# A change to a kernel

A Trainium2 kernel in raw Bass. Each change is traced through the code before it is run; then its result is given, and at the end why.

## The inputs

The reference program's inputs, by name, type and shape:

~~~text
x: float32 [8, 512, 256]
cond_1024: float32 [8, 256]
mask_BxS_bk1: bool [8, 512]
L0_cond_Wq: float32 [256, 256]
L0_cond_bq: float32 [256]
L0_cond_Wk: float32 [256, 256]
L0_cond_bk: float32 [256]
L0_cond_Wv: float32 [256, 256]
L0_cond_bv: float32 [256]
L0_cond_Wo: float32 [256, 256]
L0_cond_bo: float32 [256]
L0_cond_Wln1: float32 [256, 512]
L0_cond_bln1: float32 [512]
L0_cond_Wln2: float32 [256, 512]
L0_cond_bln2: float32 [512]
L0_cond_W1: float32 [256, 1024]
L0_cond_b1: float32 [1024]
L0_cond_W2: float32 [1024, 256]
L0_cond_b2: float32 [256]
L1_cond_W_mod: float32 [256, 1536]
L1_cond_b_mod: float32 [1536]
L1_cond_W_qkv: float32 [256, 3072]
L1_cond_W_out: float32 [1024, 256]
L1_cond_b_out: float32 [256]
L1_cond_W1: float32 [256, 1024]
L1_cond_b1: float32 [1024]
L1_cond_W2: float32 [1024, 256]
L1_cond_b2: float32 [256]
L2_cond_qkv_w: float32 [768, 256]
L2_cond_qkv_b: float32 [768]
L2_cond_proj_w: float32 [256, 256]
L2_cond_proj_b: float32 [256]
L2_cond_fc1_w: float32 [1024, 256]
L2_cond_fc1_b: float32 [1024]
L2_cond_fc2_w: float32 [256, 1024]
L2_cond_fc2_b: float32 [256]
L2_cond_ada_w: float32 [1536, 256]
L2_cond_ada_b: float32 [1536]
L3_cond_norm1_w: float32 [256]
L3_cond_norm1_b: float32 [256]
L3_cond_norm2_w: float32 [256]
L3_cond_norm2_b: float32 [256]
L3_cond_adaln1_W: float32 [256, 768]
L3_cond_adaln1_b: float32 [768]
L3_cond_adaln2_W: float32 [256, 768]
L3_cond_adaln2_b: float32 [768]
L3_cond_in_proj_W: float32 [256, 1024]
L3_cond_conv_w: float32 [512, 1, 4]
L3_cond_conv_b: float32 [512]
L3_cond_x_proj_W: float32 [512, 80]
L3_cond_dt_proj_W: float32 [16, 512]
L3_cond_dt_proj_b: float32 [512]
L3_cond_A_log: float32 [512, 32]
L3_cond_Dp: float32 [512]
L3_cond_out_proj_W: float32 [512, 256]
L3_cond_w1: float32 [256, 384]
L3_cond_w2: float32 [256, 384]
L3_cond_w3: float32 [384, 256]
~~~

## The kernel

This version passes the check below. Parts that the changes do not touch are left out, as marked.

~~~python
import concourse.bass as bass
from concourse import mybir
import math
from contextlib import ExitStack
from dataclasses import dataclass
FP32 = mybir.dt.float32
FP32R = mybir.dt.float32r
BF16 = mybir.dt.bfloat16
U8 = mybir.dt.uint8
ALU = mybir.AluOpType
ACT = mybir.ActivationFunctionType
AX = mybir.AxisListType
P = 128
B, T, D = 8, 512, 256
TT = T // P
DC = D // P
H = 16
GH = 4
NG = H // GH
MLP = 4 * D
MC = MLP // P
# ... lines 22 to 24 left out
HD = 16
# ... lines 26 to 32 left out
NJ = 2
HB = P // NJ
DTL = NS
TAPS = 4
HID = (int(2 / 3 * 2 * D) + 63) // 64 * 64
HC = HID // P
MOD0, MOD1, MOD2, MOD3 = 0, 4 * DC, 10 * DC, 16 * DC
# ... lines 40 to 49 left out
    def at(self, name, n):
        return self.of[name], self.batch * self.each.get(name, 0) + n
# ... lines 52 to 101 left out
    def transpose(self, nc, pe, ident, c, to):
        if c == 0:
            pe.wait_ge(*self.S.at("xn", TT))
        for t in range(TT):
            last = nc.tensor.transpose(to[:, t * P:(t + 1) * P], self.xn[:, t, c * P:(c + 1) * P], ident[:, :])
        last.then_inc(self.S["hT_filled"], 1)
# ... lines 108 to 122 left out
        self.S, self.ident, self.half, self.eps = S, ident, half, eps
        self.st = sb("ln_stats", [P, 2, TT, 6], FP32)
        self.mv = sb("ln_mean_var", [P, 2, TT, 2], FP32)
        self.ve = sb("ln_var_eps", [P, 2, TT], FP32)
        self.rs = sb("ln_rstd", [P, 2, TT], FP32)
        self.xn = sb("ln_xn", [P, TT, D], FP32)
# ... lines 129 to 132 left out
        S = self.S
# ... lines 134 to 139 left out
        S = self.S
# ... lines 141 to 147 left out
        S = self.S
# ... lines 149 to 152 left out
        nc.gpsimd.tensor_tensor(self.rs[:, n, :], self.ve[:, n, :], self.half[:, :], ALU.pow).then_inc(S["rstd"], 1)
    def tensor(self, nc, pe, n, banks):
        S = self.S
# ... lines 156 to 162 left out
        S = self.S
# ... lines 164 to 169 left out
        self.norm, self.x, self.mod, self.hT = norm, consts["x"], consts["mod"], hT
        self.mod0, self.n_mod, self.scale, self.shift = mod0, n_mod, scale, shift
        self.cur = sb("cur_ahead", [P, n_mod], FP32)
# ... lines 173 to 205 left out
        self.S, self.mod, self.columns = S, mod, columns
        self.rows = sb("gate_rows", [P, len(columns), D], FP32)
        self.dram = nc.dram_tensor(f"{tag}_gates_dram", (B, len(columns), D), FP32, kind="Internal").ap()
    def columns_out(self, sp):
        for k, column in enumerate(self.columns):
            for c in range(DC):
                sp.dma_start(self.dram[:, k, c * P:(c + 1) * P].rearrange("b p -> p b"),
                             self.mod[:, :, column + c],
                             allow_slow_non_contiguous=True).then_inc(self.S["gate_out"], 16)
# ... lines 215 to 220 left out
def residual(nc, dve, S, banks, bias, gate, tmp, x_b, n, filled):
    steps = (bias is not None) + (gate is not None) + 1
    for k in range(2):
        done = 2 * steps * n + steps * k
        dve.wait_ge(*S.at(filled, k + 1))
        y = banks[k] if len(banks[k].shape) == 3 else banks[k].rearrange("p (t n) -> p t n", t=2)
        over = lambda row: row.unsqueeze(1).broadcast_to([P, 2, D])
        rows = [(row, op) for row, op in ((bias, ALU.add), (gate, ALU.mult)) if row is not None]
        for n_row, (row, op) in enumerate(rows):
            nc.vector.tensor_tensor(tmp[:, k, :, :], tmp[:, k, :, :] if n_row else y, over(row), op)\
                .then_inc(S["res"], 1)
            dve.wait_ge(*S.at("res", done + n_row + 1))
        x = x_b[:, 2 * k:2 * k + 2, :]
        nc.vector.tensor_tensor(x, x, tmp[:, k, :, :], ALU.add).then_inc(S["res"], 1)
    dve.wait_ge(*S.at("res", 2 * steps * (n + 1)))
AHEAD_AT = 5
def mlp_tensor(nc, pe, S, banks, hT, w1, w2, g, norm, ahead=None):
# ... lines 238 to 264 left out
class Modulation:
    FIRST, REST = range(0, MOD1), range(MOD1, MODS)
    def __init__(self, nc, consts, io, sb, banks):
        self.nc, self.io, self.c = nc, io, consts
        self.mod, self.ident, self.ones = consts["mod"], consts["ident"], consts["ones"]
        self.w = sb("mod_w", [P, DC, MODS * P], FP32)
        self.bias = sb("mod_bias", [P, MODS], FP32)
# ... lines 272 to 284 left out
        cols = slice((self.FIRST, self.REST)[n].start * P, (self.FIRST, self.REST)[n].stop * P)
# ... lines 286 to 317 left out
    def silu(self, act):
# ... lines 319 to 369 left out
def narrow_attention_layer(nc, consts, io, tag, mod0, eps, masked, pool_of, regions):
    ident, ones, mod = consts["ident"], consts["ones"], consts["mod"]
# ... lines 372 to 375 left out
    if masked:
        scale1, shift1, gate1, scale2, shift2, gate2 = DC, 0, 2 * DC, 4 * DC, 3 * DC, 5 * DC
    else:
        scale1, shift1, gate1, scale2, shift2, gate2 = 0, DC, None, 2 * DC, 3 * DC, None
# ... lines 380 to 384 left out
    SLOTS = 3 * GH
# ... lines 386 to 391 left out
    RES_STEPS = 3 if gated else 2
# ... lines 393 to 398 left out
    if True:
# ... lines 400 to 402 left out
        w1 = sb("w1", [P, DC, MLP], FP32)
        w2 = sb("w2", [P, MC, D], FP32)
# ... lines 405 to 407 left out
        cur = sb("cur", [P, n_mod], FP32)
# ... lines 409 to 420 left out
        tmp = sb("res_tmp", [P, 2, 2, D], FP32)
        pm = sb("q_valid", [P, T], FP32) if masked else None
        scratch = nc.dram_tensor(f"{tag}_parts_dram", (DC, 2, P, SPLIT, T), BF16, kind="Internal").ap()
        psum = consts["psum"]
        bank = [psum[:, n, :] for n in range(8)]
# ... lines 426 to 434 left out
        S = Semaphores(pool_of, LN_SEMS + [
            "load", "ones", "ones_in", "zeroed", "late", "cur", "gate_out", "gate_rows", "qk_filled", "v_filled", "qk", "part1", "rest", "part2",
            "part3", "v", "parts_out0", "parts_out1", "parts_out2", "parts_out3", "stacks0", "stacks1", "valid_in",
            "mask_in", "max_filled", "max_taken", "maxT_filled", "max_part1", "max_part2", "max_rows", "st_filled",
            "exp", "av", "oT", "sum_filled", "rec", "rec_rep", "head_filled", "oT_norm", "y_filled", "res", "up_filled", "gelu",
            "down_filled", "mlp_out", "mlp_res"], {
# ... lines 441 to 449 left out
        norm = Norm(sb, S, ident, consts["half"], eps)
        hT, hT_mlp = sb("hT", [P, DC, T], FP32), sb("hT_mlp", [P, DC, T], FP32)
        ahead = NormAhead(norm, consts, sb, hT, mod0, n_mod, scale1, shift1)
        gates = Gates(nc, tag, sb, S, mod, [mod0 + gate1, mod0 + gate2]) if gated else None
# ... lines 454 to 460 left out
        def late_sync(sp):
            for to, of in ((w1, "w1"), (w2, "w2")):
                sp.dma_start(to[:, :, :], io[tag + of].rearrange("(c p) n -> p c n", p=P)).then_inc(S["late"], 16)
            for to, of in ((bo, "bo"), (b2, "b2")):
                sp.dma_start(to[:, :], io[tag + of].unsqueeze(0).broadcast_to([P, D])).then_inc(S["late"], 16)
            sp.dma_start(b1[:, :], io[tag + "b1"]).then_inc(S["late"], 16)
            if gated:
                gates.columns_out(sp)
            sp.wait_ge(*S.at("zeroed", 1))
            wo_v = io[tag + "wo"].rearrange("(g j d) n -> j d g n", j=GH, d=HD)
            for j in range(GH):
                sp.dma_start(wo[j * 2 * HD:j * 2 * HD + HD, :, :], wo_v[j]).then_inc(S["late"], 16)
# ... lines 473 to 654 left out
        first = First(
            S=S, load=load, sync=first_sync, rstd=lambda pool: norm.gpsimd(nc, pool, 0),
            stats=lambda dve: ahead.stats(nc, dve, 0, 0), scaled=lambda dve: ahead.scaled(nc, dve, 0, 0),
            xn=norm.xn, hT=hT, cur=ahead.cur, scale=scale1, shift=shift1,
# ... lines 659 to 725 left out
        def mlp_residual(pool, x_b):
            over = lambda row: row.unsqueeze(1).broadcast_to([P, 2, D])
            for k in range(2):
                done = RES_STEPS * k - 2 * RES_STEPS
                half, x_half = tmp[:, k, :, :], x_b[:, 2 * k:2 * k + 2, :]
                pool.wait_ge(*S.at("mlp_out", k - 1))
                nc.gpsimd.tensor_tensor(half, half, over(b2[:, :]), ALU.add).then_inc(S["mlp_res"], 1)
                pool.wait_ge(*S.at("mlp_res", done + 1))
                if gated:
                    nc.gpsimd.tensor_tensor(half, half, over(gates.rows[:, 1, :]), ALU.mult).then_inc(S["mlp_res"], 1)
                    pool.wait_ge(*S.at("mlp_res", done + 2))
                nc.gpsimd.tensor_tensor(x_half, x_half, half, ALU.add).then_inc(S["mlp_res"], 1)
        def sync_batch(sp, b, F):
            more, more2, x_b = about(b)
# ... lines 740 to 757 left out
        def gpsimd_batch(pool, b, F):
            more, more2, x_b = about(b)
# ... lines 760 to 774 left out
        def vector_batch(dve, b, F):
            more, more2, x_b = about(b)
# ... lines 777 to 794 left out
                    nc.vector.tensor_copy(cur[:, :], mod[:, b, mod0:mod0 + n_mod]).then_inc(S["cur"], 1)
# ... lines 796 to 852 left out
        def scalar_batch(act, b, F):
            more, more2, x_b = about(b)
# ... lines 855 to 857 left out
            for n in range(0, TILES, 2):
# ... lines 859 to 861 left out
                nc.scalar.activation(probs[:, n % SLOTS:n % SLOTS + 2, :], pair(n), ACT.Exp,
                                     scale=float(HD) ** -0.5).then_inc(S["exp"], 1)
# ... lines 864 to 882 left out
            for j in range(MC):
# ... lines 884 to 889 left out
                nc.scalar.activation(g[:, j, :], bank[UP_BANKS[j % 4]],
                                     ACT.Gelu_apprx_tanh if masked else ACT.Gelu,
                                     bias=b1[:, j:j + 1]).then_inc(S["gelu"], 1)
# ... lines 893 to 903 left out
        def tensor_batch(pe, b, F):
            more, more2, x_b = about(b)
            def slot_free(pe, slot):
                of = slot - len(LATE_RING)
                rows = sum(rows_slot(gg) < of for gg in range(1, NG))
# ... lines 909 to 949 left out
            def spread(gg):
# ... lines 951 to 953 left out
                for t in range(TT):
                    rows = rec_rep[:, gg, t, :, :].rearrange("p j r -> p (j r)")
# ... lines 956 to 1087 left out
def wide_attention_layer(nc, consts, io, tag, mod0, eps, pool_of, regions):
    ident, ones, mod, x = consts["ident"], consts["ones"], consts["mod"], consts["x"]
    shift1, scale1, gate1, shift2, scale2, gate2 = (k * DC for k in range(6))
    n_mod = 6 * DC
    PAIRS = H // 2
    UNITS = PAIRS * TT
# ... lines 1094 to 1096 left out
    SLOTS = 4
# ... lines 1098 to 1104 left out
    RES_STEPS = 3
    if True:
# ... lines 1107 to 1109 left out
        w1 = sb("w1", [P, DC, MLP], FP32)
        w2 = sb("w2", [P, MC, D], FP32)
        bo, b2 = (sb(n, [P, D], FP32) for n in ("bo", "b2"))
        b1 = sb("b1", [P, MC], FP32)
        cur = sb("cur", [P, n_mod], FP32)
# ... lines 1115 to 1121 left out
        tmp = sb("res_tmp", [P, 2, 2, D], FP32)
        psum = consts["psum"]
        bank = [psum[:, n, :] for n in range(8)]
        S = Semaphores(pool_of, LN_SEMS + [
            "load", "late", "cur", "gate_out", "gate_rows", "proj_filled", "proj", "st_filled", "neg_max", "exp", "rec",
            "normed", "tr_filled0", "tr_filled1", "probs_T0", "probs_T1", "av", "oT", "y_filled", "res", "up_filled",
            "gelu", "down_filled"], {
            "cur_ahead": 1, "stats": 2 * TT, "aggr": 2 * TT, "var_eps": 2, "rstd": 2, "xn": 2 * TT, "hT_filled": 2 * DC,
            "hT": 2 * DC, "cur": 1, "gate_rows": 16, "proj_filled": PROJ, "proj": PROJ,
# ... lines 1131 to 1133 left out
        norm = Norm(sb, S, ident, consts["half"], eps)
        hT, hT_mlp = sb("hT", [P, DC, T], FP32), sb("hT_mlp", [P, DC, T], FP32)
        ahead = NormAhead(norm, consts, sb, hT, mod0, n_mod, scale1, shift1)
        gates = Gates(nc, tag, sb, S, mod, [mod0 + gate1, mod0 + gate2])
# ... lines 1138 to 1143 left out
        def late_sync(sp):
            for to, of in ((wo, "wo"), (w1, "w1"), (w2, "w2")):
                sp.dma_start(to[:, :, :], io[tag + of].rearrange("(c p) n -> p c n", p=P)).then_inc(S["late"], 16)
            for to, of in ((bo, "bo"), (b2, "b2")):
                sp.dma_start(to[:, :], io[tag + of].unsqueeze(0).broadcast_to([P, D])).then_inc(S["late"], 16)
            sp.dma_start(b1[:, :], io[tag + "b1"]).then_inc(S["late"], 16)
        def project(pair, which, to):
            cols = slice(pair * P, (pair + 1) * P)
# ... lines 1152 to 1163 left out
        def projected(pair, which, of):
# ... lines 1165 to 1169 left out
            else:
                half = slice(pair % 2 * 2, pair % 2 * 2 + 2)
# ... lines 1172 to 1183 left out
        def exponential(u):
            for j in range(2):
                nc.scalar.activation(probs[:, u % SLOTS, j, :], bank[QK + 2 * (u % 2) + j], ACT.Exp,
                                     bias=neg_max[:, u % SLOTS, j:j + 1],
# ... lines 1188 to 1225 left out
        first = First(
            S=S, load=load, sync=nothing, rstd=lambda pool: norm.gpsimd(nc, pool, 0),
            stats=lambda dve: ahead.stats(nc, dve, 0, 0), scaled=lambda dve: ahead.scaled(nc, dve, 0, 0),
            xn=norm.xn, hT=hT, cur=ahead.cur, scale=scale1, shift=shift1, gpsimd=first_gpsimd,
# ... lines 1230 to 1236 left out
        def sync_batch(sp, b, F):
            more, n_mlp, x_b = about(b)
# ... lines 1239 to 1241 left out
            if S.batch:
                sp.wait_ge(*S.at("res", 0))
# ... lines 1244 to 1249 left out
        def gpsimd_batch(pool, b, F):
            more, n_mlp, x_b = about(b)
# ... lines 1252 to 1263 left out
            if F:
                pool.wait_ge(*S.at("oT", PAIRS))
                pool.wait_ge(*S.at("rstd", n_mlp + 1))
                F.gpsimd(pool)
                F.gpsimd_second(pool)
        def vector_batch(dve, b, F):
            more, n_mlp, x_b = about(b)
            nc.vector.tensor_copy(cur[:, :], mod[:, bass.ds(b, 1), mod0:mod0 + n_mod]
                                  .rearrange("p b m -> p (b m)")).then_inc(S["cur"], 1)
# ... lines 1273 to 1299 left out
            dve.wait_ge(*S.at("gate_rows", 16))
# ... lines 1301 to 1316 left out
        def scalar_batch(act, b, F):
            more, n_mlp, x_b = about(b)
# ... lines 1319 to 1327 left out
            for u in range(UNITS):
# ... lines 1329 to 1341 left out
                if u in AHEAD_AT_UNIT and more:
                    c = AHEAD_AT_UNIT.index(u)
                    act.wait_ge(*S.at("cur_ahead", 1))
                    act.wait_ge(*S.at("hT_filled", c + 1))
                    nc.scalar.activation(hT[:, c, :], bank[PROJ_BANK], ACT.Identity,
                                         bias=ahead.cur[:, shift1 + c:shift1 + c + 1],
                                         scale=ahead.cur[:, scale1 + c:scale1 + c + 1]).then_inc(S["hT"], 1)
# ... lines 1349 to 1355 left out
            act.wait_ge(*S.at("cur", 1))
# ... lines 1357 to 1361 left out
            for j in range(MC):
                if j == 1 and F:
                    F.scalar_gelu(act)
                act.wait_ge(*S.at("up_filled", j + 1))
                nc.scalar.activation(g[:, j, :], bank[UP_BANKS[j % 4]], ACT.Gelu,
                                     bias=b1[:, j:j + 1]).then_inc(S["gelu"], 1)
# ... lines 1368 to 1374 left out
        def tensor_batch(pe, b, F):
            more, n_mlp, x_b = about(b)
# ... lines 1377 to 1411 left out
            def project_ahead(u):
# ... lines 1413 to 1415 left out
                elif S.batch:
                    pe.wait_ge(*S.at("res", 1 - RES_STEPS))
                project(pair_of(m), m % 3, bank[PROJ_BANK])
            def rows_ahead(u):
# ... lines 1420 to 1426 left out
                if u in AHEAD_AT_UNIT and more:
                    c = AHEAD_AT_UNIT.index(u)
                    if c == 0:
                        pe.wait_ge(*S.at("proj", IN_LOOP))
                        pe.wait_ge(*S.at("xn", TT))
# ... lines 1432 to 1436 left out
                    last.then_inc(S["hT_filled"], 1)
# ... lines 1438 to 1467 left out
            for t in range(TT):
                last = project_out(t, range(PAIRS - 1, PAIRS))
                if t % 2:
                    last.then_inc(S["y_filled"], 1)
# ... lines 1472 to 1486 left out
            for j in range(MC):
# ... lines 1488 to 1492 left out
                last.then_inc(S["up_filled"], 1)
                if j == LEAD_AT_UP and more:
                    pe.wait_ge(*S.at("proj", IN_LOOP + 2))
                    pe.wait_ge(*S.at("res", 2 * 3))
# ... lines 1497 to 1508 left out
            for t in range(TT):
                for j in range(MC):
                    last = nc.tensor.matmul(bank[6 + t // 2][:, (t % 2) * D:(t % 2 + 1) * D],
                                            g[:, j, t * P:(t + 1) * P], w2[:, j, :],
                                            start=(j == 0), stop=(j == MC - 1))
                    if t % 2 and j == MC - 1:
                        last.then_inc(S["down_filled"], 1)
# ... lines 1516 to 1520 left out
        def body(following):
            for part in (range(JOINED), range(JOINED, B)):
                F = following if part.stop == B else None
# ... lines 1524 to 1543 left out
                            scalar_batch(act, b, F)
                    @block.tensor
                    def _(pe):
                        for b in part:
                            S.batch = b - part.start
                            tensor_batch(pe, b, F)
# ... lines 1550 to 1556 stand in the diff
    PAD = TAPS - 1
    GROUPS = NS // NJ
    UNITS = 2 * GROUPS * IC
    OPS = TT * NJ
    DECAYS, HS, HCS, CS = 3, 3, 4, 4
    PAIRS_AHEAD = 6
    RES_STEPS = 2
    ADDED_AT = tuple(range(4 * IC, 8 * IC, IC))
# ... lines 1565 to 1571 stand in the diff
    CUR_AFTER = UNITS // 4
    SKEW = 2
    ROWS = DTL + 2 * NS
    dt_rows = (slice(0, DTL), slice(2 * NS, 2 * NS + DTL))
    c_rows = (slice(DTL, DTL + NS), slice(0, NS))
    b_rows = (slice(DTL + NS, DTL + 2 * NS), slice(NS, 2 * NS))
    x_cols = (slice(0, ROWS), slice(DTL, DTL + ROWS))
    half = lambda k: slice(HB * k, HB * (k + 1))
# ... lines 1580 to 1582 left out
    if True:
        sb = Arena(nc, tag, regions)
# ... lines 1585 to 1588 left out
        w1, w2 = sb("w1", [P, DC, HID], FP32), sb("w2", [P, DC, HID], FP32)
        w3 = sb("w3", [P, HC, D], FP32)
# ... lines 1591 to 1594 left out
        cur = sb("cur", [P, n_mod], FP32)
# ... lines 1596 to 1602 left out
        S = Semaphores(pool_of, LN_SEMS + [
            "zeroed", "load", "load_a", "a_neg", "gather", "late", "cur", "gate_out", "gate_rows", "pads", "in_filled", "in_taken", "tap0", "taps", "xs",
            "dc_filled", "dc", "bT_filled", "bT", "c_out", "dt_filled", "dt", "y_first", "y_init", "dtx",
            "dtxT_filled", "dtxT", "zero", "c_rep", "dtxB", "dtxB_pool", "decay", "bx_filled", "scan",
            "hc", "hc_last", "norm_bias", "mlp_add", "y_sum", "y_added", "gated", "y_filled", "res", "up_filled", "silu", "prod",
            "down_filled"], {
            "cur_ahead": 1, "stats": 2 * TT, "aggr": 2 * TT, "var_eps": 2, "rstd": 2, "xn": 2 * TT, "hT_filled": 2 * DC,
# ... lines 1610 to 1619 left out
        psum = consts["psum"]
        bank = [psum[:, n, :] for n in range(8)]
# ... lines 1622 to 1629 left out
        norm = Norm(sb, S, ident, consts["half"], eps)
        hT = sb("hT", [P, DC, T], FP32)
        ahead = NormAhead(norm, consts, sb, hT, mod0, n_mod, scale1, shift1)
        dc = sb("dt_and_c", [ROWS, 2, T], FP32)
        gates = Gates(nc, tag, sb, S, mod, [mod0 + gate1, mod0 + gate2])
        hT_mlp = sb("hT_mlp", [P, DC, T], FP32)
        tmp = sb("res_tmp", [P, 2, 2, D], FP32)
        hid = sb("hid", [P, HC, T], FP32)
# ... lines 1638 to 1645 left out
        hc = sb("hc", [P, HCS, 2, T], FP32)
        mlp_tmp = hc[:, HCS - 1, :, :].rearrange("p s (t n) -> p s t n", n=D)
# ... lines 1648 to 1662 left out
        def late_sync(sp):
            for to, of in ((wout, "wout"), (w1, "w1"), (w2, "w2"), (w3, "w3")):
                sp.dma_start(to[:, :, :], io[tag + of].rearrange("(c p) n -> p c n", p=P)).then_inc(S["late"], 16)
        def gather_columns(dve):
            for k in range(2):
                nc.vector.tensor_copy(gather[half(k), :], ident[half(k), half(k)]).then_inc(S["gather"], 1)
        def negative_a(act):
# ... lines 1670 to 1672 left out
            nc.scalar.activation(a_neg[:, :, :, :], a_neg[:, :, :, :], ACT.Copy, scale=-1.0).then_inc(S["a_neg"], 1)
            act.wait_ge(*S.at("a_neg", 2))
        def scale_pair(q):
            k, c = q // IC, q % IC
            w, g, _ = split(k * IC)
            for op in (2 * c, 2 * c + 1)[0:NJ - pool_ops(k) if c == IC - 1 else NJ]:
                t, j = op // NJ, op % NJ
                nc.scalar.activation(dtx_B[:, (k + 1) % 2, t, :, j, :],
                                     dtx_T[:, w, t, :].rearrange("p (b d) -> p b d", d=HB), ACT.Copy,
                                     scale=b_T[:, w, t, NJ * g + j:NJ * g + j + 1]).then_inc(S["dtxB"], 1)
        def scale_last(k, ops):
            w, g, _ = split(k * IC)
            t = TT - 1
            for j in ops:
                nc.gpsimd.tensor_scalar(dtx_B[:, (k + 1) % 2, t, :, j, :],
                                        dtx_T[:, w, t, :].rearrange("p (b d) -> p b d", d=HB),
                                        b_T[:, w, t, NJ * g + j:NJ * g + j + 1], 1.0,
                                        ALU.mult, ALU.mult).then_inc(S["dtxB_pool"], 1)
        def decay_unit(i):
            w, g, c = split(i)
            for s in range(2):
                nc.scalar.activation(decay[:, i % DECAYS, s, 1:T], dt_rep[:, w, c, s, 1:T], ACT.Exp,
                                     scale=a_neg[:, g, c, s:s + 1]).then_inc(S["decay"], 1)
        def c_of(i):
            return c_rep[:, i // IC % CS, :].unsqueeze(1).broadcast_to([P, 2, T])
        def fill_bx(i):
            k, c = i // IC, i % IC
            for s in range(2):
                for t in range(TT):
                    last = nc.tensor.transpose(
                        bx_psum(i)[:, s, t * P:(t + 1) * P],
                        dtx_B[:, (k + 1) % 2, t, 2 * c + s, :, :].rearrange("p j d -> p (j d)"), ident[:, :])
            last.then_inc(S["bx_filled"], 1)
        def between_sync(sp):
# ... lines 1707 to 1709 left out
            for c in range(IC):
                sp.wait_ge(*S.at("dt", c + 1))
                for s in range(2):
                    for j in range(NJ):
                        sp.dma_start(dt_rep[half(j), :, c, s, :], dt_all[half(s), c, :, :]).then_inc(s_dt_rep[c], 16)
            sp.wait_ge(*S.at("c_out", 32))
        def pads(pool):
# ... lines 1717 to 1723 stand in the diff
            if end:
                norm.gpsimd(nc, pool, 1 if begin else 0)
            if begin:
                pool.wait_ge(*S.at("taps", 2 * (TAPS - 1) * IC))
                nc.gpsimd.memset(decay[:, :, :, 0:1], 0.0).then_inc(S["zero"], 1)
# ... lines 1729 to 1733 left out
        def convolve(dve):
            dve.wait_ge(*S.at("pads", 2))
            for c in range(IC):
                for j in range(1, TAPS):
                    for w in range(2):
# ... lines 1739 to 1743 left out
                        nc.vector.scalar_tensor_tensor(xs[:, c, w, :], src, cw[:, c, j:j + 1], xs[:, c, w, :],
                                                       ALU.mult, ALU.add).then_inc(S["taps"], 1)
        def between_vector(dve, x_end, nxt, gate):
            end, begin = x_end is not None, nxt < B
            if end:
                for c in range(IC):
# ... lines 1750 to 1755 stand in the diff
                nc.vector.scalar_tensor_tensor(y[:, c, :], xs[:, c, 1, ::-1], dp[:, c:c + 1], y[:, c, :],
                                               ALU.mult, ALU.add).then_inc(S["y_init"], 1)
            if end:
                dve.wait_ge(*S.at("gate_rows", 16))
                residual(nc, dve, S, [psum[:, 4, :], psum[:, 5, :]], None, gates.rows[:, 0, :], tmp, x_end, 0,
                         "y_filled")
                norm.stats(nc, dve, x_end, 1 if begin else 0)
# ... lines 1763 to 1765 left out
            if end:
                norm.scaled(nc, dve, x_end, 1 if begin else 0)
            if begin:
                for c in range(IC // 2, IC):
                    y_init(c)
                for c in range(IC):
                    dve.wait_ge(*S.at("dt", c + 1))
                    dve.wait_ge(*S.at("y_init", c + 1))
                    nc.vector.tensor_tensor(xs[:, c, :, :], dt_all[:, c, :, :], xs[:, c, :, :],
                                            ALU.mult).then_inc(S["dtx"], 1)
            if end:
                for j in range(HC):
# ... lines 1778 to 1785 stand in the diff
                act.wait_ge(*S.at("in_filled", c + 1))
                nc.scalar.activation(xp[:, c, PAD:PAD + T], bank[banks[c]], ACT.Copy).then_inc(S["in_taken"], 1)
                act.wait_ge(*S.at("in_taken", c + 1))
                for w in range(2):
                    src = xp[:, c, 0:T] if w == 0 else xp[:, c, T + 2 * PAD - 1:2 * PAD - 1:-1]
                    nc.scalar.activation(xs[:, c, w, :], src, ACT.Identity, bias=cb[:, c:c + 1],
                                         scale=cw[:, c, 0:1]).then_inc(S["tap0"], 1)
        def between_scalar(act, end, begin, nxt):
            if begin and end:
                act.wait_ge(*S.at("cur_ahead", 1))
                ahead.scalar(nc, act, 0, bank[0:DC])
                act.wait_ge(*S.at("cur", 1))
                act.wait_ge(*S.at("hc", UNITS - 1))
# ... lines 1799 to 1807 stand in the diff
            def silu_x(c):
                for w in range(2):
                    act.wait_ge(*S.at("taps", 2 * ((TAPS - 1) * c + TAPS - 2) + w + 1))
                    nc.scalar.activation(xs[:, c, w, :], xs[:, c, w, :], ACT.Silu).then_inc(S["xs"], 1)
            def y_first(c):
                act.wait_ge(*S.at("xs", 2 * (c + 1)))
                if end:
                    act.wait_ge(*S.at("gated", c + 1))
                nc.scalar.activation(y[:, c, :], xs[:, c, 0, :], ACT.Copy,
                                     scale=dp[:, c:c + 1]).then_inc(S["y_first"], 1)
            def softplus(c):
                act.wait_ge(*S.at("dt_filled", c + 1))
                nc.scalar.activation(dt_all[:, c, :, :], dt_banks(c), ACT.Softplus, bias=dtb[:, c:c + 1])\
# ... lines 1821 to 1827 left out
            def silu_up(j):
                act.wait_ge(*S.at("up_filled", j + 1))
                nc.scalar.activation(hid[:, j, :], bank[UP_BANKS[j][0]], ACT.Silu).then_inc(S["silu"], 1)
# ... lines 1831 to 1866 left out
            if end:
                for j in range(1, HC):
# ... lines 1869 to 1882 left out
        def between_tensor(pe, end, begin):
            if end:
                pe.wait_ge(*S.at("gated", IC))
                for t in range(TT):
                    for c in range(IC):
                        last = nc.tensor.matmul(bank[4 + t // 2][:, (t % 2) * D:(t % 2 + 1) * D],
                                                sz[:, c, t * P:(t + 1) * P], wout[:, c, :],
# ... lines 1890 to 1895 stand in the diff
                    last = nc.tensor.matmul(bank[DC_BANKS[w]][0:ROWS, :], xpw[:, c, x_cols[w]], xs[:, c, w, :],
                                            start=(c == 0), stop=(c == IC - 1))
                    if c == IC - 1:
                        last.then_inc(S["dc_filled"], 1)
            def project_dt(c):
# ... lines 1901 to 1905 left out
                if c == 2 and end:
                    pe.wait_ge(*S.at("res", 2 * 2))
# ... lines 1908 to 1913 left out
            def fill_dtx_T(c):
# ... lines 1915 to 1917 left out
                for w in range(2):
                    if c:
                        pe.wait_ge(*S.at("dtxT", 2 * (c - 1) + w + 1))
                    for t in range(TT):
                        last = nc.tensor.transpose(bank[w][:, t * P:(t + 1) * P], xs[:, c, w, t * P:(t + 1) * P],
                                                   ident[:, :])
# ... lines 1924 to 1929 left out
            def project_up(j):
# ... lines 1931 to 1938 left out
                last.then_inc(S["up_filled"], 1)
# ... lines 1940 to 1966 left out
            if end:
# ... lines 1968 to 1971 left out
                pe.wait_ge(*S.at("prod", HC))
                if begin:
                    first_fill(1)
                for t in range(TT):
                    for j in range(HC):
                        last = nc.tensor.matmul(bank[6 + t // 2][:, (t % 2) * D:(t % 2 + 1) * D],
                                                hid[:, j, t * P:(t + 1) * P], w3[:, j, :],
                                                start=(j == 0), stop=(j == HC - 1))
                    if t % 2:
                        last.then_inc(S["down_filled"], 1)
# ... lines 1982 to 2002 left out
        first = First(
            S=S, load=load, sync=first_sync, rstd=lambda pool: norm.gpsimd(nc, pool, 0),
            stats=lambda dve: ahead.stats(nc, dve, 0, 0), scaled=lambda dve: ahead.scaled(nc, dve, 0, 0),
            xn=norm.xn, hT=hT, cur=ahead.cur, scale=scale1, shift=shift1,
            gpsimd_begin=zero_gpsimd, gpsimd_heads=pads, gpsimd=lambda pool: between_gpsimd(pool, False, True),
            tensor_project=first_tensor_project, tensor_end=lambda pe: between_tensor(pe, False, True),
            vector_down=convolve, vector_end=first_vector_end,
# ... lines 2010 to 2017 stand in the diff
                sp.wait_ge(*S.at("dtxT_filled", 0))
            for k in range(UNITS // IC):
# ... lines 2020 to 2040 stand in the diff
                k = i // IC + 1
                if i % IC == (1 if k == 1 else 0) and k < UNITS // IC:
                    if k >= 2:
                        pool.wait_ge(*S.at("bx_filled", IC * (k - 1) - FILLED))
                    elif S.batch:
                        pool.wait_ge(*S.at("down_filled", 0))
# ... lines 2047 to 2054 left out
                if i in (HCS - 2, HCS - 1) and S.batch:
                    k = i - (HCS - 2)
                    x_half = x[:, b - 1, 2 * k:2 * k + 2, :]
                    pool.wait_ge(*S.at("res", k - 1))
                    nc.gpsimd.tensor_tensor(x_half, x_half, mlp_tmp[:, k, :, :], ALU.add).then_inc(S["mlp_add"], 1)
# ... lines 2060 to 2063 left out
                nc.gpsimd.tensor_tensor(hc[:, i % HCS, :, :], h[:, i % HS, :, :], c_of(i),
                                        ALU.mult).then_inc(S["hc"], 1)
                if i == STATS_AFTER and begin:
                    pool.wait_ge(*S.at("aggr", TT))
                    nc.gpsimd.tensor_scalar(mid_ve[:, :], mid_mv[:, :, 1], eps, None, ALU.add).then_inc(S["var_eps"], 1)
                    pool.wait_ge(*S.at("var_eps", 1))
                    nc.gpsimd.tensor_tensor(mid_rs[:, :], mid_ve[:, :], consts["half"][:, :],
                                            ALU.pow).then_inc(S["rstd"], 1)
                if i == BIAS_AFTER and begin:
                    pool.wait_ge(*S.at("rstd", 1))
                    nc.gpsimd.tensor_scalar(mid_ve[:, :], mid_mv[:, :, 0], -1.0, None, ALU.mult)\
                        .then_inc(S["norm_bias"], 1)
                    pool.wait_ge(*S.at("norm_bias", 1))
                    nc.gpsimd.tensor_tensor(mid_bias[:, :], mid_ve[:, :], mid_rs[:, :], ALU.mult)\
                        .then_inc(S["norm_bias"], 1)
                if i == CUR_AFTER:
                    nc.gpsimd.tensor_copy(cur[:, :], mod[:, b, mod0:mod0 + n_mod]).then_inc(S["cur"], 1)
# ... lines 2081 to 2084 left out
        def vector_batch(dve, b):
            begin, x_of_b = about(b)
            def scan_unit(i):
# ... lines 2088 to 2093 left out
                if i >= HS:
                    dve.wait_ge(*S.at("hc", i - HS + 1))
                both = lambda part: part.rearrange("p s t -> p (s t)")
                nc.vector.tensor_tensor_scan(both(h[:, i % HS, :, :]), both(decay[:, i % DECAYS, :, :]),
                                             both(bx_psum(i)), 0.0, ALU.mult, ALU.add).then_inc(S["scan"], 1)
            def gate(c):
                dve.wait_ge(*S.at("y_sum", UNITS - IC + c + 1))
                nc.vector.tensor_tensor(sz[:, c, :], y_psum[:, c, :], sz[:, c, :], ALU.mult).then_inc(S["gated"], 1)
            for i in range(UNITS):
                scan_unit(i)
                w, g, c = split(i)
                if i in RESIDUAL_AFTER and S.batch:
                    k = RESIDUAL_AFTER.index(i)
                    dve.wait_ge(s_dt_rep[IC - 1], dt_rep_of(b))
                    dve.wait_ge(*S.at("down_filled", k - 1))
                    nc.vector.tensor_tensor(mlp_tmp[:, k, :, :], bank[6 + k].rearrange("p (t n) -> p t n", t=2),
                                            gates.rows[:, 1, :].unsqueeze(1).broadcast_to([P, 2, D]),
                                            ALU.mult).then_inc(S["res"], 1)
                if i == STATS_AFTER and begin:
                    for t in range(TT):
                        nc.vector.bn_stats(mid_st[:, t, :], x[:, b + 1, t, :]).then_inc(S["stats"], 1)
                    dve.wait_ge(*S.at("stats", TT))
                    for t in range(TT):
                        nc.vector.bn_aggr(mid_mv[:, t, :], mid_st[:, t, :]).then_inc(S["aggr"], 1)
                if i == UNITS - 1:
# ... lines 2119 to 2121 left out
                    nc.vector.tensor_tensor(hc[:, i % HCS, :, :], h[:, i % HS, :, :], c_of(i),
                                            ALU.mult).then_inc(S["hc_last"], 1)
            between_vector(dve, x_of_b, b + 1, gate)
        def scalar_batch(act, b):
            begin, x_of_b = about(b)
            def scales(q):
# ... lines 2128 to 2130 left out
                if k == 1 and c == 2 and S.batch:
                    act.wait_ge(*S.at("down_filled", 0))
# ... lines 2133 to 2141 left out
            for i in range(UNITS):
# ... lines 2143 to 2146 left out
                if i == SCALED_AFTER and begin:
                    act.wait_ge(*S.at("norm_bias", 2))
                    act.wait_ge(*S.at("bx_filled", UNITS - IC - FILLED))
                    for t in range(TT):
                        nc.scalar.activation(norm.xn[:, t, :], x[:, b + 1, t, :], ACT.Identity,
                                             bias=mid_bias[:, t:t + 1], scale=mid_rs[:, t:t + 1]).then_inc(S["xn"], 1)
            between_scalar(act, True, begin, b + 1)
        def tensor_batch(pe, b):
# ... lines 2155 to 2163 left out
            def y_sum(i):
                w, g, c = split(i)
                if i in (IC - 2, IC - 1) and S.batch:
                    pe.wait_ge(*S.at("res", i - (IC - 1)))
                if i == UNITS - 1:
                    pe.wait_ge(*S.at("hc_last", 1))
                else:
                    pe.wait_ge(*S.at("hc", i + 1))
# ... lines 2172 to 2176 left out
            def y_add(c):
                if S.batch:
                    pe.wait_ge(*S.at("y_init", c + 1 - IC))
                nc.tensor.matmul(y_psum[:, c, :], ident[:, :], y[:, c, :], start=False, stop=False)                    .then_inc(S["y_added"], 1)
# ... lines 2181 to 2273 left out
BODY_SEMS = 60
# ... lines 2275 to 2288 left out
REGIONS2 = [
# ... lines 2290 to 2298 left out
    (213472, 219648, "ln_stats ln_mean_var ln_var_eps ln_rstd cur gate_diag gate_rows b2 b1 rec"),
    (219648, 227840, "qk"),
]
REGIONS3 = [
    (51744, 81440, "silu_z y w1 w2 w3 wout"),
# ... lines 2304 to 2310 left out
    (159424, 180128, "dtx_T b_T gate_rows a_neg gather dtb dp cur mid_stats mid_mean_var mid_var_eps mid_rstd mid_bias"),
    (180128, 196512, "hc"),
    (180128, 196512, "dt"),
    (196544, 229312, "dtx_B"),
    (196544, 212928, "hT_mlp res_tmp hid"),
# ... lines 2316 to 2319 left out
def program(nc, io, out):
    for name, dt, rows in (("valid", FP32, B), ("valid16", BF16, B), ("bar16", BF16, B), ("ones16", BF16, 1)):
        io[name] = nc.dram_tensor(f"{name}_dram", (rows, T), dt, kind="Internal").ap()
    with ExitStack() as ctx:
        sb = lambda n, s, d: ctx.enter_context(nc.sbuf_tensor(n, s, d))
        consts = {"x": sb("x_sb", [P, B, TT, D], FP32), "ident": sb("ident", [P, P], FP32),
                  "ones": sb("ones", [P, P], FP32), "mod": sb("mod", [P, B, MODS], FP32),
                  "half": sb("minus_half", [P, TT], FP32)}
        pools = [[ctx.enter_context(nc.semaphore(f"body{k}_{n}")) for n in range(BODY_SEMS)] for k in range(2)]
        consts["all_sems"] = range(pools[0][0].num, pools[1][-1].num + 1)
        consts["psum"] = ctx.enter_context(nc.psum_tensor("psum", [P, 8, T], FP32))
        first0, alone0, body0 = narrow_attention_layer(nc, consts, io, "l0_", MOD0, 1e-5, False, pools[0], REGIONS0)
        first1, body1 = wide_attention_layer(nc, consts, io, "l1_", MOD1, 1e-5, pools[1], REGIONS1)
        first2, alone2, body2 = narrow_attention_layer(nc, consts, io, "l2_", MOD2, 1e-6, True, pools[0], REGIONS2)
# ... lines 2334 to 2340 stand in the diff
        body1(first2)
        body2(first3)
        body3()
# ... lines 2344 to 2351 stand in the diff
    from concourse.bass_utils import run_bass_kernel_spmd
    nc = bacc.Bacc("TRN2", target_bir_lowering=False, num_devices=1)
    given = {k: np.asarray(v) for k, v in inputs.items()}
    arrays, io = {}, {}
    for name, lay in _INPUTS.items():
        a = np.ascontiguousarray(lay(given))
        arrays[f"in_{name}"] = a
        io[name] = nc.dram_tensor(f"in_{name}", a.shape, mybir.dt.from_np(a.dtype), kind="ExternalInput").ap()
    out = nc.dram_tensor("out_x", (B, T, D), FP32, kind="ExternalOutput").ap()
# ... lines 2361 to 2363 left out
~~~

## The check

Each version is built for the chip and then run in the instruction-level simulator with its race detector on. The run must end, and the outputs must be finite and agree with the reference within bounds. A version can fail by a data race, a semaphore race, a deadlock, NaN or inf, wrong values, a read of memory that it has not written, or a refusal by the build. The simulator fills memory that was never written with NaN and refuses most reads of bytes that still belong to an earlier tile.

## Change 1, to the kernel above

~~~diff
--- before.py
+++ after.py
@@ -1550,7 +1550,7 @@
                 S.batch = 0
                 nc.all_engine_barrier(sems_to_clear=consts["all_sems"] if F else S.range)
         return first, body
-def mamba_layer(nc, consts, io, tag, mod0, eps, store, pool_of, regions):
+def mamba_layer(nc, consts, io, tag, mod0, eps, store, store_half, pool_of, regions):
     ident, ones, mod, x = consts["ident"], consts["ones"], consts["mod"], consts["x"]
     shift1, scale1, gate1, shift2, scale2, gate2 = (k * DC for k in range(6))
     n_mod = 6 * DC
@@ -1565,7 +1565,7 @@
     pool_ops = lambda k: 1 + k % 2
     scaled = lambda groups: sum(OPS - pool_ops(k % GROUPS) for k in range(1, groups + 1))
     pool_scaled = lambda groups: sum(pool_ops(k % GROUPS) for k in range(1, groups + 1))
-    RESIDUAL_AFTER, STORE_AT = (1, 2), 3
+    RESIDUAL_AFTER, STORE_AT, ROWS_FIRST_AT = (1, 2), 3, 10
     FILLED = 2
     DECAYED = DECAYS - 1
     STATS_AFTER, BIAS_AFTER, COLUMNS_AFTER, SCALED_AFTER = UNITS // 2, UNITS // 2 + 4, UNITS - 4, UNITS - 4
@@ -1717,7 +1717,104 @@
             nc.gpsimd.memset(xp[:, :, 0:PAD], 0.0).then_inc(S["pads"], 1)
             pool.wait_ge(*S.at("pads", 1))
             nc.gpsimd.memset(xp[:, :, PAD + T:], 0.0).then_inc(S["pads"], 1)
+        rows = lambda k: slice(2 * k, 2 * k + 2)
+        cols = lambda k: slice(2 * k * P, (2 * k + 2) * P)
+        TAIL_UP = ((2, 3), (6, 7), (4, 5))
+        def tail_gpsimd(pool):
+            for k in range(2):
+                pool.wait_ge(*S.at("aggr", 2 * (k + 1)))
+                nc.gpsimd.tensor_scalar(norm.ve[:, 0, rows(k)], norm.mv[:, 0, rows(k), 1], eps, None, ALU.add)\
+                    .then_inc(S["var_eps"], 1)
+                pool.wait_ge(*S.at("var_eps", k + 1))
+                nc.gpsimd.tensor_tensor(norm.rs[:, 0, rows(k)], norm.ve[:, 0, rows(k)], consts["half"][:, rows(k)],
+                                        ALU.pow).then_inc(S["rstd"], 1)
+        def tail_vector(dve, x_end):
+            dve.wait_ge(*S.at("gate_rows", 16))
+            for k in range(2):
+                dve.wait_ge(*S.at("y_filled", k + 1))
+                nc.vector.tensor_tensor(tmp[:, k, :, :], bank[4 + k].rearrange("p (t n) -> p t n", t=2),
+                                        gates.rows[:, 0, :].unsqueeze(1).broadcast_to([P, 2, D]),
+                                        ALU.mult).then_inc(S["res"], 1)
+                dve.wait_ge(*S.at("res", RES_STEPS * k + 1))
+                nc.vector.tensor_tensor(x_end[:, rows(k), :], x_end[:, rows(k), :], tmp[:, k, :, :],
+                                        ALU.add).then_inc(S["res"], 1)
+                dve.wait_ge(*S.at("res", RES_STEPS * (k + 1)))
+                for t in (2 * k, 2 * k + 1):
+                    nc.vector.bn_stats(norm.st[:, 0, t, :], x_end[:, t, :]).then_inc(S["stats"], 1)
+                dve.wait_ge(*S.at("stats", 2 * (k + 1)))
+                for t in (2 * k, 2 * k + 1):
+                    nc.vector.bn_aggr(norm.mv[:, 0, t, :], norm.st[:, 0, t, :]).then_inc(S["aggr"], 1)
+                dve.wait_ge(*S.at("rstd", k + 1))
+                dve.wait_ge(*S.at("hT_filled", 0))
+                for t in (2 * k, 2 * k + 1):
+                    nc.vector.tensor_scalar(norm.xn[:, t, :], x_end[:, t, :], norm.mv[:, 0, t, 0:1],
+                                            norm.rs[:, 0, t:t + 1], ALU.subtract, ALU.mult).then_inc(S["xn"], 1)
+            for k in range(2):
+                for j in range(HC):
+                    dve.wait_ge(*S.at("silu", HC * k + j + 1))
+                    nc.vector.tensor_tensor(hid[:, j, cols(k)], hid[:, j, cols(k)], bank[TAIL_UP[j][1]][:, cols(k)],
+                                            ALU.mult).then_inc(S["prod"], 1)
+            residual(nc, dve, S, bank[0:2], None, gates.rows[:, 1, :], mlp_tmp, x_end, 1, "down_filled")
+        def tail_scalar(act):
+            act.wait_ge(*S.at("cur", 1))
+            act.wait_ge(*S.at("hc", UNITS - 1))
+            act.wait_ge(*S.at("hc_last", 1))
+            def take_rows(k):
+                for c in range(DC):
+                    act.wait_ge(*S.at("hT_filled", DC * k + c + 1))
+                    nc.scalar.activation(hT_mlp[:, c, cols(k)], bank[c][:, cols(k)], ACT.Identity,
+                                         bias=cur[:, shift2 + c:shift2 + c + 1],
+                                         scale=cur[:, scale2 + c:scale2 + c + 1]).then_inc(S["hT"], 1)
+            def silu_half(k, j):
+                act.wait_ge(*S.at("up_filled", HC * k + j + 1))
+                nc.scalar.activation(hid[:, j, cols(k)], bank[TAIL_UP[j][0]][:, cols(k)],
+                                     ACT.Silu).then_inc(S["silu"], 1)
+            take_rows(0)
+            silu_half(0, 0)
+            silu_half(0, 1)
+            take_rows(1)
+            silu_half(0, 2)
+            for j in range(HC):
+                silu_half(1, j)
+        def tail_tensor(pe):
+            def transpose_rows(k):
+                pe.wait_ge(*S.at("xn", 2 * (k + 1)))
+                for c in range(DC):
+                    for t in (2 * k, 2 * k + 1):
+                        last = nc.tensor.transpose(bank[c][:, t * P:(t + 1) * P], norm.xn[:, t, c * P:(c + 1) * P],
+                                                   ident[:, :])
+                    last.then_inc(S["hT_filled"], 1)
+            def up_half(k, j):
+                if j == 0:
+                    pe.wait_ge(*S.at("hT", DC * (k + 1)))
+                if k:
+                    pe.wait_ge(*S.at("prod", j + 1))
+                elif j == 2:
+                    pe.wait_ge(*S.at("res", RES_STEPS + 1))
+                for to, w in zip(TAIL_UP[j], (w1, w2)):
+                    for c in range(DC):
+                        last = nc.tensor.matmul(bank[to][:, cols(k)], w[:, c, j * P:(j + 1) * P], hT_mlp[:, c, cols(k)],
+                                                start=(c == 0), stop=(c == DC - 1))
+                last.then_inc(S["up_filled"], 1)
+            transpose_rows(0)
+            up_half(0, 0)
+            up_half(0, 1)
+            transpose_rows(1)
+            up_half(0, 2)
+            for j in range(HC):
+                up_half(1, j)
+            for k in range(2):
+                pe.wait_ge(*S.at("prod", HC * (k + 1)))
+                for t in (2 * k, 2 * k + 1):
+                    for j in range(HC):
+                        last = nc.tensor.matmul(bank[k][:, (t % 2) * D:(t % 2 + 1) * D],
+                                                hid[:, j, t * P:(t + 1) * P], w3[:, j, :],
+                                                start=(j == 0), stop=(j == HC - 1))
+                last.then_inc(S["down_filled"], 1)
         def between_gpsimd(pool, end, begin):
+            if not begin:
+                tail_gpsimd(pool)
+                return
             if begin and end:
                 pool.wait_ge(*S.at("scan", UNITS))
                 pads(pool)
@@ -1750,6 +1847,9 @@
                     gate(c)
             if begin and end:
                 convolve(dve)
+            if not begin:
+                tail_vector(dve, x_end)
+                return
             def y_init(c):
                 dve.wait_ge(*S.at("y_first", c + 1))
                 dve.wait_ge(*S.at("xs", 2 * (c + 1)))
@@ -1778,8 +1878,6 @@
                     dve.wait_ge(*S.at("silu", j + 1))
                     nc.vector.tensor_tensor(hid[:, j, :], hid[:, j, :], bank[UP_BANKS[j][1]],
                                             ALU.mult).then_inc(S["prod"], 1)
-                if not begin:
-                    mlp_residual(dve, x_end)
         def take_x(act, banks):
             act.wait_ge(*S.at("pads", 2))
             for c in range(IC):
@@ -1799,9 +1897,8 @@
                 act.wait_ge(*S.at("hc_last", 1))
                 take_x(act, IN_BANKS)
             elif end:
-                act.wait_ge(*S.at("cur", 1))
-                act.wait_ge(*S.at("hc", UNITS - 1))
-                act.wait_ge(*S.at("hc_last", 1))
+                tail_scalar(act)
+                return
             def silu_z(c):
                 act.wait_ge(*S.at("in_filled", IC + c + 1))
                 nc.scalar.activation(sz[:, c, :], bank[IN_BANKS[c]], ACT.Silu).then_inc(S["in_taken"], 1)
@@ -1890,6 +1987,9 @@
                                                 start=(c == 0), stop=(c == IC - 1))
                     if t % 2:
                         last.then_inc(S["y_filled"], 1)
+            if not begin:
+                tail_tensor(pe)
+                return
             def project_x(c):
                 pe.wait_ge(*S.at("xs", 2 * (c + 1)))
                 for w in range(2):
@@ -2010,8 +2110,6 @@
             scalar_heads=lambda act: take_x(act, FIRST_BANKS), scalar_end=first_scalar_end)
         def about(b):
             return b + 1 < B, x[:, b, :, :]
-        def mlp_residual(dve, x_b):
-            residual(nc, dve, S, bank[6:8], None, gates.rows[:, 1, :], mlp_tmp, x_b, 1, "down_filled")
         def sync_batch(sp, b):
             begin, x_of_b = about(b)
             if S.batch:
@@ -2020,21 +2118,25 @@
                 if k == STORE_AT and b:
                     sp.wait_ge(*S.at("mlp_add", 0))
                     store(sp, b - 1)
-                if k == STORE_AT:
+                if k == (STORE_AT if b else ROWS_FIRST_AT):
                     gates.rows_in(sp, b)
                 w, g, _ = split(k * IC)
-                if k == 2 and b == 0:
-                    late_sync(sp)
-                    gates.columns_out(sp)
                 if k >= CS:
                     sp.wait_ge(*S.at("hc", IC * (k - CS + 1)))
                 for j in range(NJ):
                     sp.dma_start(c_rep[half(j), k % CS, :],
                                  c_dram[w, NJ * g + j, :].unsqueeze(0).broadcast_to([HB, T]))\
                         .then_inc(S["c_rep"], 16)
+                if k == CS - 1 and b == 0:
+                    late_sync(sp)
+                    gates.columns_out(sp)
                 sp.wait_ge(*S.at("c_rep", 16 * NJ * (k + 1)))
             if begin:
                 between_sync(sp)
+            else:
+                for k in range(2):
+                    sp.wait_ge(*S.at("res", 2 * RES_STEPS + RES_STEPS * (k + 1)))
+                    store_half(sp, b, k)
         def gpsimd_batch(pool, b):
             begin, x_of_b = about(b)
             for i in range(UNITS - 1):
@@ -2334,7 +2436,10 @@
         s_out = nc.alloc_semaphore("out")
         def store(sp, b):
             sp.dma_start(out[b].rearrange("(t p) d -> p t d", p=P), consts["x"][:, b, :, :]).then_inc(s_out, 16)
-        first3, body3 = mamba_layer(nc, consts, io, "l3_", MOD3, 1e-5, store, pools[1], REGIONS3)
+        def store_half(sp, b, k):
+            sp.dma_start(out[b].rearrange("(t p) d -> p t d", p=P)[:, 2 * k:2 * k + 2, :],
+                         consts["x"][:, b, 2 * k:2 * k + 2, :]).then_inc(s_out, 16)
+        first3, body3 = mamba_layer(nc, consts, io, "l3_", MOD3, 1e-5, store, store_half, pools[1], REGIONS3)
         setup = Modulation(nc, consts, io, Arena(nc, "in", REGIONS_SETUP), (consts["psum"][:, 2, :], consts["psum"][:, 5, :]))
         alone0(setup)
         body0(first1)
@@ -2344,8 +2449,7 @@
         with nc.Block() as block:
             @block.sync
             def _(sp):
-                store(sp, B - 1)
-                sp.wait_ge(s_out, 16 * B)
+                sp.wait_ge(s_out, 16 * (B + 1))
 def kernel(**inputs):
     import numpy as np
     import concourse.bacc as bacc
~~~

### Trace

1. The hunks, in order.
 - `mamba_layer` gains `store_half`.
 - `ROWS_FIRST_AT = 10` is new.
 - `tail_gpsimd`, `tail_vector`, `tail_scalar` and `tail_tensor` are new. They use `norm.*` slot 0, `tmp`, `hT_mlp`, `hid`, `mlp_tmp`, banks 0 to 7, and `aggr`, `var_eps`, `rstd`, `res`, `stats`, `xn`, `hT_filled`, `hT`, `up_filled`, `silu`, `prod`, `down_filled`.
 - Four of the `between_*` functions (gpsimd, vector, scalar, tensor) return into a tail when `begin` is false; the old final `mlp_residual` goes.
 - `sync_batch` moves `late_sync`/`columns_out` from k=2 to after the k=3 `c_rep` DMAs, moves batch 0's `rows_in` to k=10, and stores batch 7 in halves.
 - The last block waits `16 * (B + 1)`.

2. Sizes: HID = (341+63)//64*64 = 384, so HC=3; DC=2, TT=4, RES_STEPS=2. `begin` is `b + 1 < B`, so only b=7 takes a tail. The prologue calls pass `begin` True or nxt=0, so they keep the old path.

3. Do the bases agree in b=7? `stats` has 2*TT per batch: mid statistics, then the MLP norm. In b=7 the mid block is skipped, so the tail counts from 0: stats 2 and 4, aggr 2 and 4, rstd 1 and 2. For `res`, a batch gives 4 in the first residual and 2 at units 1 and 2 of the next batch, whose readers wait `at("res", k - 1)`. At the tail the counter stands at its base. It goes to 1, 2 for k=0 and 3, 4 for k=1. The waits `RES_STEPS * k + 1` are 1 and 3, and `RES_STEPS * (k + 1)` are 2 and 4. They match.

4. DVE against Pool. k=0: bn_stats of t=0,1, wait stats 2, bn_aggr, aggr 2. Pool waits aggr 2, writes `ve[:,0,0:2]`, waits var_eps 1, writes `rs`, and increments rstd to 1. DVE waits rstd 1 and then reads `mv` and `rs`. The read of `mv` follows its own bn_aggr through Pool's wait, so the same-engine hazard that the Trainium skill's Vector page describes is covered. k=1 uses t=2,3 and rows 2:4. Operands are [P,2] in SBUF, legal for Pool.

5. Is `xn` free when DVE writes it? `hT_filled` at 0 says all transposes of `xn` in batch 6 finished. No PE work of this tail gates k=1, so DVE cannot wait on a transpose that waits on it.

6. PE start. `pe.wait_ge(*S.at("gated", IC))` follows every `y_sum`, hence `hc_last` and the final scan; the y_psum and bx readers are finished. y matmuls write banks 4 and 5. DVE reads bank 4 after y_filled 1 while PE may write bank 5: different banks. `transpose_rows(0)` writes banks 0,1 columns 0:256 after xn 2.

7. PE order: T0, up(0,0), up(0,1), T1, up(0,2), up(1,0..2), down. ACT order: take0, silu(0,0), silu(0,1), take1, silu(0,2), silu(1,0..2). Can T1 write banks 0,1 while take0 reads them? up(0,0) waits hT 2, which both reads of take0 give, and T1 follows on PE. Closed. For take1, hT_filled reaches 3, 4, matching `DC * k + c + 1`.

8. Banks of the up projections: j=0 is (2,3), j=1 is (6,7), j=2 is (4,5). up(0,2) overwrites the banks of y. `pe.wait_ge(*S.at("res", RES_STEPS + 1))` is 3, the k=1 multiply that read bank 5; bank 4 was read by res 1. Banks 6,7 likely held `y_psum`, whose readers are finished by the `gated` wait of step 6. up(1,j) writes columns 256:512 of banks that held half 0. It waits prod j+1, and prod j+1 was issued after silu j+1, so ACT and DVE readers are both done. For j=2 the wait is 3. Each `to` runs c=0 with start and c=1 at once, so the bank-wide clear that the Trainium skill's PSUM page describes cuts no open group.

9. Does the crossing of engines close a cycle? up(1,0) needs hT 4 and prod 1. prod 1 is issued on DVE after xn 4, and needs silu 1, from up(0,0). hT 4 needs T1, which needs xn 4. DVE's k=1 needs only y_filled 2 and rstd 2. silu(0,2) needs up(0,2), already ahead of up(1,0) on PE. prod 4..6 wait silu 4..6, from up_filled 4..6. No cycle.

10. Down: k=0 waits prod 3 and writes bank 0; t=0 columns 0:256, t=1 columns 256:512. Bank 0's last reader is take1, behind the hT 4 wait of up(1,0). k=1 waits prod 6 and writes bank 1. The increment stands outside the t loop, so down_filled reaches 1 and 2. `residual(..., bank[0:2], ..., 1, "down_filled")` has steps=2, done = 4+2k, waits 5 then 7, and a last wait of 8. DVE reads bank 0 while PE writes bank 1. Clean.

11. Overlays. `hT_mlp res_tmp hid` shares bytes with `dtx_B`, last read by PE's bx transposes. `tmp`'s first write follows y_filled, `hT_mlp`'s follows hT_filled, and `hid`'s follows up_filled; all come after those transposes on PE. `mlp_tmp` is hc slot 3, whose last unit was read by a y_sum before `gate`. `cur` is still waited for in `tail_scalar`.

12. Stores. SP waits 4+2(k+1) = 6 and 8; at 6 the k=0 add is complete, at 8 the k=1 add. `store_half(0)` reads rows 0:2 while DVE writes rows 2:4, disjoint. s_out: batches 0 to 6 give 7 stores and batch 7 gives 2; 9*16 = 144 = 16*(B+1). Batch 6 is stored in b=7 at k=3.

13. Does batch 0 reach k=10? NS stands in left-out lines. The loop has `UNITS // IC` = NS trips; `L3_cond_A_log` of [512, 32] suits NS = 32, giving 32 trips, though the printed lines do not state it. gate_rows is first needed at `dve.wait_ge(*S.at("gate_rows", 16))` after the scans in batch 0, since the unit-1 and unit-2 use is under `S.batch`. `columns_out` is issued at k=3, ahead of `rows_in` on SP.

14. `late_sync` moves only later, past no wait of SP except trip k=2's c_rep. The weights' first readers are after the scans; their `late` wait is not printed. A later start adds no reader before it and no new overlap with an earlier occupant. The k=3 c_rep DMAs have no hc wait, so nothing blocks it.

15. The riskiest new access is up(0,2) into banks 4 and 5 while the k=1 residual reads bank 5, closed by the wait on res 3; the next is up(1,j), closed by prod j+1. Counts, banks and stores all close. The residual doubt is the hidden NS and the hidden `rows_in` and `late` waits. The forecast is a pass.

Verdict before the run: it passes the check (chance of passing: 84 in 100).

### Result

The version passed the check. It also gave the right result on a Trainium2 chip.

## Why change 1 passed

A near version failed with a data race:

~~~text
PsumBankConflict: PSUM bank conflict (core 0): PE WRITE(psum) and the earlier DVE READ(psum) both use PSUM bank 3, partitions 0-31, and nothing orders them: the earlier instruction is DVE instruction #4701 and engine PE is only synchronized with DVE instructions through #4700.
Prior Instruction I-37742 : DVE TensorTensor wait:S[body1_52]>=22 out=[dt.float32@l3__hid_182_set:[[1536, 128], [1, 256]]] in=[dt.float32@l3__hid_182_set:[[1536, 128], [1, 256]], dt.float32@psum_set+1536:[[4096, 128], [1, 256]]] op=AluOpType.mult  update:S[body1_53]++1
[cut]
~~~

From that version to this one:

~~~diff
--- before.py
+++ after.py
@@ -1788,5 +1788,7 @@
                 if j == 0:
                     pe.wait_ge(*S.at("hT", DC * (k + 1)))
-                if j == 2:
+                if k:
+                    pe.wait_ge(*S.at("prod", j + 1))
+                elif j == 2:
                     pe.wait_ge(*S.at("res", RES_STEPS + 1))
                 for to, w in zip(TAIL_UP[j], (w1, w2)):
~~~

The easiest place to break is the second half of the up projection. In `tail_tensor`, `up_half(1, j)` writes columns 256:512 of the banks in `TAIL_UP[j]`, while DVE and ACT may still be reading columns 0:256 of the same banks. Different columns do not help: the Trainium skill's PSUM page states that engines must be kept apart by bank and quadrant. That rule decides the case, and the message applies it.

`pe.wait_ge(*S.at("prod", j + 1))` under `if k:` keeps it right. Product j+1 reads `bank[TAIL_UP[j][1]]` and is issued after `silu` j+1, the ACT read of the partner bank, so one wait covers both readers.

The near version lacked that wait for k=1. Its PE had only `hT` 4 before `up_half(1, 0)`, which reaches back to the last `xn` write on DVE. The message fits: PE is synchronized through #4700, and #4701 is the next DVE instruction, the multiply for k=0, j=0. Its input `psum_set+1536` is bank 3, columns 0:256, the second bank of `TAIL_UP[0]`. The `silu` wait of 22 is seven batches of 3, plus 1. The PE write is not printed in full, but `up_half(1, 0)` into bank 3 is the likely one.

The trace in hindsight. The forecast was right. Step 8 decided it: it placed `up_half(1, j)` in columns 256:512 of banks holding half 0 and closed both readers with `prod` j+1. Step 9 showed that this wait adds no cycle. Step 15 ranked the write into banks 4 and 5 first, and the access that the near version broke second. Step 2 rested on prologue bodies left out, steps 11 and 13 on constants and helpers left out, step 14 on an unprinted `late` wait. Step 8's earlier contents of banks 6 and 7 were a guess. The pass settles these doubts for the simulator's check; the separate chip run gave the right result.

To carry over. When a projection is split into column halves that reuse the same PSUM banks, check that the second half's first write waits for every engine's read of the first half in that bank, even though the columns are disjoint.
